# Causal masking of the attention weights: moved from mask matmuls in PSUM before the exponential to selects on the GpSimd engine after it

A Trainium2 kernel in raw Bass, reviewed for correctness before it was run.

## The reference

~~~python
import numpy as np
import jax
import jax.numpy as jnp
def _softmax(x, axis=-1):
    return jax.nn.softmax(x, axis=axis)
def _gelu(x):
    return jax.nn.gelu(x, approximate=True)
def _silu(x):
    return jax.nn.silu(x)
def _sigmoid(x):
    return jax.nn.sigmoid(x)
def _layernorm(x, axis=-1, eps=1e-05):
    m = jnp.mean(x, axis=axis, keepdims=True)
    v = jnp.var(x, axis=axis, keepdims=True)
    return (x - m) / jnp.sqrt(v + eps)
def _scatter_add(tgt, idx, src, axis=0):
    return tgt.at[idx].add(src)
def _segment_sum(src, seg, n):
    return jax.ops.segment_sum(src, seg, n)
kernel_name = 'mk_adaln_d1_jaxref_r8_812131'
def setup_inputs(seed: int=0):
    np.random.seed(seed)
    _w = jnp.asarray
    def _L0_attn_setup():
        import jax, jax.numpy as jnp
        import numpy as np
        DIM = 128
        HEADS = 16
        HEAD_DIM = DIM // HEADS
        def apply_rope(x):
            B, S, H, D = x.shape
            half = D // 2
            freqs = 1.0 / 10000.0 ** (jnp.arange(half, dtype=jnp.float32) / half)
            pos = jnp.arange(S, dtype=jnp.float32)
            angles = pos[:, None] * freqs[None, :]
            sin = jnp.sin(angles)[None, :, None, :]
            cos = jnp.cos(angles)[None, :, None, :]
            x1, x2 = (x[..., :half], x[..., half:])
            return jnp.concatenate([x1 * cos - x2 * sin, x1 * sin + x2 * cos], axis=-1)
        key = jax.random.key(seed)
        ks = jax.random.split(key, 5)
        x = jax.random.normal(ks[0], (2, 256, DIM), dtype=jnp.float32)
        s = 1.0 / np.sqrt(DIM)
        qkv_w = jax.random.uniform(ks[1], (3 * DIM, DIM), minval=-s, maxval=s, dtype=jnp.float32)
        qkv_b = jax.random.uniform(ks[2], (3 * DIM,), minval=-s, maxval=s, dtype=jnp.float32)
        proj_w = jax.random.uniform(ks[3], (DIM, DIM), minval=-s, maxval=s, dtype=jnp.float32)
        proj_b = jax.random.uniform(ks[4], (DIM,), minval=-s, maxval=s, dtype=jnp.float32)
        return {'x': x, 'qkv_w': qkv_w, 'qkv_b': qkv_b, 'proj_w': proj_w, 'proj_b': proj_b}
    _L0_attn_in = _L0_attn_setup()
    def _L0_ffn_setup():
        import jax, jax.numpy as jnp
        import numpy as np
        NUM_EXPERTS = 160
        TOP_K = 8
        ROUTED_SCALE = 2.5
        HIDDEN = 128
        INTER = 64
        key = jax.random.key(seed)
        ks = jax.random.split(key, 7)
        B, S = (1, 256)
        return {'hidden_states': jax.random.normal(ks[0], (B, S, HIDDEN), dtype=jnp.float32), 'router_w': jax.random.normal(ks[1], (NUM_EXPERTS, HIDDEN), dtype=jnp.float32) * 0.02, 'expert_bias': jnp.zeros((NUM_EXPERTS,), dtype=jnp.float32), 'w_gate': jax.random.normal(ks[2], (NUM_EXPERTS, INTER, HIDDEN), dtype=jnp.float32) * 0.02, 'w_down': jax.random.normal(ks[3], (NUM_EXPERTS, HIDDEN, INTER), dtype=jnp.float32) * 0.02, 'w_gate_shared': jax.random.normal(ks[4], (INTER, HIDDEN), dtype=jnp.float32) * 0.02, 'w_down_shared': jax.random.normal(ks[5], (HIDDEN, INTER), dtype=jnp.float32) * 0.02}
    _L0_ffn_in = _L0_ffn_setup()
    _L0_c = _w((lambda *s: np.random.randn(*s).astype(np.float32) * 0.05)(16, 128))
    _L0_wmod = _w((lambda *s: np.random.randn(*s).astype(np.float32) * 0.05)(128, 6 * 128) * 128 ** (-0.5))
    _d = {'L0_attn_x': _L0_attn_in['x'], 'L0_attn_qkv_w': _L0_attn_in['qkv_w'], 'L0_attn_qkv_b': _L0_attn_in['qkv_b'], 'L0_attn_proj_w': _L0_attn_in['proj_w'], 'L0_attn_proj_b': _L0_attn_in['proj_b'], 'L0_ffn_router_w': _L0_ffn_in['router_w'], 'L0_ffn_expert_bias': _L0_ffn_in['expert_bias'], 'L0_ffn_w_gate': _L0_ffn_in['w_gate'], 'L0_ffn_w_down': _L0_ffn_in['w_down'], 'L0_ffn_w_gate_shared': _L0_ffn_in['w_gate_shared'], 'L0_ffn_w_down_shared': _L0_ffn_in['w_down_shared'], 'L0_c': _L0_c, 'L0_wmod': _L0_wmod}
    _x0 = _d['L0_attn_x']
    _d['L0_attn_x'] = jax.random.normal(jax.random.fold_in(jax.random.key(seed), 1), (16, 512, 128), dtype=_x0.dtype)
    del _x0
    return _d
def reference(L0_attn_x, L0_attn_qkv_w, L0_attn_qkv_b, L0_attn_proj_w, L0_attn_proj_b, L0_ffn_router_w, L0_ffn_expert_bias, L0_ffn_w_gate, L0_ffn_w_down, L0_ffn_w_gate_shared, L0_ffn_w_down_shared, L0_c, L0_wmod):
    def _L0_attn_ref(x, qkv_w, qkv_b, proj_w, proj_b):
        import jax, jax.numpy as jnp
        import numpy as np
        DIM = 128
        HEADS = 16
        HEAD_DIM = DIM // HEADS
        def apply_rope(x):
            B, S, H, D = x.shape
            half = D // 2
            freqs = 1.0 / 10000.0 ** (jnp.arange(half, dtype=jnp.float32) / half)
            pos = jnp.arange(S, dtype=jnp.float32)
            angles = pos[:, None] * freqs[None, :]
            sin = jnp.sin(angles)[None, :, None, :]
            cos = jnp.cos(angles)[None, :, None, :]
            x1, x2 = (x[..., :half], x[..., half:])
            return jnp.concatenate([x1 * cos - x2 * sin, x1 * sin + x2 * cos], axis=-1)
        B, S, D = x.shape
        qkv = x @ qkv_w.T + qkv_b
        q, k, v = jnp.split(qkv, 3, axis=-1)
        q = q.reshape(B, S, HEADS, HEAD_DIM)
        k = k.reshape(B, S, HEADS, HEAD_DIM)
        v = v.reshape(B, S, HEADS, HEAD_DIM)
        q = apply_rope(q)
        k = apply_rope(k)
        scale = 1.0 / np.sqrt(HEAD_DIM)
        attn = jnp.einsum('bqhd,bkhd->bhqk', q, k) * scale
        mask = jnp.triu(jnp.ones((S, S), dtype=bool), k=1)
        attn = jnp.where(mask[None, None], -1000000000.0, attn)
        attn = jax.nn.softmax(attn, axis=-1)
        out = jnp.einsum('bhqk,bkhd->bqhd', attn, v).reshape(B, S, D)
        return out @ proj_w.T + proj_b
    def _L0_ffn_ref(hidden_states, router_w, expert_bias, w_gate, w_down, w_gate_shared, w_down_shared):
        import jax, jax.numpy as jnp
        import numpy as np
        NUM_EXPERTS = 160
        TOP_K = 8
        ROUTED_SCALE = 2.5
        HIDDEN = 128
        INTER = 64
        B, S, H = hidden_states.shape
        x = hidden_states.reshape(-1, H)
        T = x.shape[0]
        logits = x @ router_w.T + expert_bias[None, :]
        probs = jax.nn.sigmoid(logits)
        top_w, top_idx = jax.lax.top_k(probs, TOP_K)
        top_w = top_w / (jnp.sum(top_w, axis=-1, keepdims=True) + 1e-09)
        top_w = top_w * ROUTED_SCALE
        combine = jnp.zeros((T, NUM_EXPERTS), dtype=x.dtype)
        combine = combine.at[jnp.arange(T)[:, None], top_idx].set(top_w)
        h1 = jax.nn.silu(jnp.einsum('th,eih->eti', x, w_gate))
        h1w = h1 * combine.T[:, :, None]
        routed = jnp.einsum('eti,ehi->th', h1w, w_down)
        shared = jax.nn.silu(x @ w_gate_shared.T) @ w_down_shared.T
        return (routed + shared).reshape(B, S, H)
    x = L0_attn_x
    mod = (_silu(L0_c) @ L0_wmod).reshape(L0_c.shape[0], 6, 1, -1)
    sa, ca, ga, sb, cb, gb = (mod[:, 0], mod[:, 1], mod[:, 2], mod[:, 3], mod[:, 4], mod[:, 5])
    ga = (2 * (ga >= 0) - 1) * jnp.maximum(jnp.abs(ga), 0.25)
    gb = (2 * (gb >= 0) - 1) * jnp.maximum(jnp.abs(gb), 0.25)
    h = _layernorm(x, axis=-1) * (1 + ca) + sa
    x = x + ga * _L0_attn_ref(h, L0_attn_qkv_w, L0_attn_qkv_b, L0_attn_proj_w, L0_attn_proj_b)
    h = _layernorm(x, axis=-1) * (1 + cb) + sb
    x = x + gb * _L0_ffn_ref(h, L0_ffn_router_w, L0_ffn_expert_bias, L0_ffn_w_gate, L0_ffn_w_down, L0_ffn_w_gate_shared, L0_ffn_w_down_shared)
    return x
_drawn_inputs = setup_inputs
def setup_inputs(seed=0):
    import zlib
    import numpy as np
    out = dict(_drawn_inputs(seed))
    spreads = {'L0_ffn_expert_bias': (0.0, 0.8)}
    factors = {'L0_attn_qkv_w': 5.559,
     'L0_attn_qkv_b': 6.662,
     'L0_attn_proj_w': 4.401,
     'L0_attn_proj_b': 4.331,
     'L0_ffn_router_w': 8.0,
     'L0_ffn_w_gate': 8.0,
     'L0_ffn_w_down': 8.0,
     'L0_ffn_w_gate_shared': 8.0,
     'L0_ffn_w_down_shared': 8.0,
     'L0_c': 3.022,
     'L0_wmod': 2.897}
    for name, (base, spread) in spreads.items():
        noise = np.random.default_rng([zlib.crc32(name.encode()), seed]).standard_normal(out[name].shape)
        drawn = base * np.exp(spread * noise) if base else spread * noise
        out[name] = jnp.asarray(drawn.astype(out[name].dtype))
    for name, factor in factors.items():
        out[name] = (out[name] * factor).astype(out[name].dtype)
    return out
~~~

## The kernel before

This version passed the check below.

Parts that the change does not touch are left out, as marked.

~~~python
from contextlib import ExitStack
import concourse.bass as bass
import concourse.mybir as mybir
from concourse.alu_op_type import AluOpType as ALU
F32, BF16, I32, U32 = mybir.dt.float32, mybir.dt.bfloat16, mybir.dt.int32, mybir.dt.uint32
ACT = mybir.ActivationFunctionType
AX = mybir.AxisListType
P = 128
NB, S, D = 16, 512, 128
NT = S // P
H, HD = 16, 8
NE, TOPK, INTER = 160, 8, 64
NPAGE = NE + NB * S * TOPK // P
GRP = 4
NGRP = NPAGE // GRP
PCOL = -(-NPAGE // P)
SLOTS = 8
MAXROW = 48
Q_RUNS = ((0, (0, 0, 0)), (3, (1, 1)), (5, (2,)))
K_RUNS = ((0, (0, 1, 2)), (3, (0, 1)), (5, (0,)))
EPS = 1e-5
SCALE = 1.0 / HD ** 0.5
NEG = -3.0e38
WROW = INTER + D
TAKEN = float(2 ** 18)
TILES = 8
BPT = 7
BODIES = 4
LONE = NGRP // 4 - BPT * BODIES
class Events:
# ... lines 31 to 36 left out
    def wait(self, eng, name, n):
        wait(eng, self.sem, n * len(self.names) + self.names.index(name) + 1)
def wait(eng, sem, value):
    if value > 0:
        eng.wait_ge(sem, value)
def merge(*streams):
    timed = []
    for order, (steps, start, end, *lag) in enumerate(streams):
        share = (end - start) / len(steps)
        for k, step in enumerate(steps):
            for j, (name, f) in enumerate(step.items()):
                at = start + share * (k + 0.5 + j * (lag[0] if lag else 0.9) / max(len(step) - 1, 1))
                timed.append((at, order, k, j, {name: f}))
    return [t[-1] for t in sorted(timed, key=lambda t: t[:4])]
def run(eng_name, eng, steps):
    for step in steps:
        if eng_name in step:
            step[eng_name](eng)
def build(nc, x, wts, bvec, brow, wexp, wds, const, constb, out):
    with ExitStack() as ctx:
        def sb(name, shape, dt=F32):
            return ctx.enter_context(nc.sbuf_tensor(name, shape, dt))
        def sem(name):
            return ctx.enter_context(nc.semaphore(name))
        qd = nc.dram_tensor("q_stacks", (NB, 2, 64, 8 * S), BF16, kind="Internal").ap()
        kd = nc.dram_tensor("k_stacks", (NB, 2, 64, 8 * S), BF16, kind="Internal").ap()
        pages = nc.dram_tensor("pages", (NPAGE * P, D), F32, kind="Internal").ap()
        results = nc.dram_tensor("results", (NPAGE * P, D), F32, kind="Internal").ap()
        ends_d = nc.dram_tensor("page_ends", (1, NB * NE), F32, kind="Internal").ap()
        table_d = nc.dram_tensor("page_table", (PCOL * P,), I32, kind="Internal").ap()
        nw = wts.shape[1]
        w_all = sb("w_all", [P, nw])
        col = {}
        at = 0
        for name, width in (("wq", D), ("wqr", D), ("wk", D), ("wkr", D), ("wv", D), ("wp", D), ("rw", NE),
                            ("wmod", 6 * D), ("cT", NB), ("wgs", INTER), ("bq", 1), ("bqr", 1), ("bk", 1),
                            ("bkr", 1), ("bp", 1)):
            col[name] = w_all[:, at:at + width]
            at += width
        assert at == nw
        bv_bc = sb("bv_bc", [P, D])
        eb_row = sb("eb_row", [1, NE])
        wds_sb = sb("wds_sb", [INTER, D])
        c_all = sb("c_all", [P, const.shape[1]])
        cosT, sinT = c_all[:, 0:S], c_all[:, S:2 * S]
        ident = c_all[:, 2 * S:2 * S + P]
        iota_e = c_all[:, 2 * S + P:2 * S + P + NE]
        page_no = c_all[:, 2 * S + P + NE:2 * S + P + NE + PCOL]
        cb_all = sb("cb_all", [P, 10 * P], BF16)
        identb, upper, onesb, pick_lo, pick_hi, late = (cb_all[:, i * P:(i + 1) * P] for i in range(6))
        mask_w = cb_all[:, 6 * P:10 * P]
        masked = sb("masked", [P, 2, S], BF16)
        ones_row = sb("ones_row", [1, P])
        zero_row = sb("zero_row", [1, NE])
        zerob = sb("zerob", [P, S], BF16)
        oneb = sb("oneb", [P, S], BF16)
        mhalf = sb("mhalf", [P, NT])
        silu_c = sb("silu_c", [P, NB])
        sig_c = sb("sig_c", [P, NB])
        mod = sb("mod", [P, 6, NB])
        gsign = sb("gsign", [P, 2, NB])
        gabs = sb("gabs", [P, 2, NB])
        gneg = sb("gneg", [P, 2, NB])
        ga_bp = sb("ga_bp", [P, NB])
        xr = sb("xr", [P, NB * NT, D])
        vh = sb("vh", [P, NB, S])
        qm = sb("qm", [P, 2, 2, S], BF16)
        km = sb("km", [P, 2, 2, S], BF16)
        qe = sb("qe", [P, 2, 2, S], BF16)
        ke = sb("ke", [P, 2, 2, S], BF16)
        prob = sb("prob", [P, 20, S])
        v_ext = sb("v_ext", [P, NT, H, 32])
        stat = sb("stat", [P, NT, 6])
# ... lines 110 to 155 left out
        filled = sb("filled", [1, NE], BF16)
        fill = sb("fill", [1, NE])
        total = sb("total", [1, NE])
        total_i = sb("total_i", [1, NE], I32)
# ... lines 160 to 165 left out
        bank = [ctx.enter_context(nc.psum_tensor(f"bank{i}", [P, 512], F32)) for i in range(8)]
        MX, ST, PV, MA, MB = bank[0:2], bank[2:5], bank[5], bank[6], bank[7]
        s_const, s_x, s_zero, s_set, s_zfill, s_rest = (
            sem(n) for n in ("s_const", "s_x", "s_zero", "s_set", "s_zfill", "s_rest"))
        s_modd, s_modp, s_moda = sem("s_modd"), sem("s_modp"), sem("s_moda")
        pre_d = Events(sem("pre_d"), ["stats", "aggr", "var", "xn", "q_a", "q_b", "q", "k_a", "k_b", "k", "v"])
        pre_g = Events(sem("pre_g"), ["rstd", "q_rest", "q_3", "k_rest", "k_3"])
        pre_a = Events(sem("pre_a"), ["hT", "q_1", "q_2", "k_1", "k_2"])
        pre_p = Events(sem("pre_p"), ["T", "q_a", "q_b", "k_a", "k_b", "v"])
        s_store = {"q": sem("s_store_q"), "k": sem("s_store_k")}
        s_mxp, s_mxd = sem("s_mxp"), sem("s_mxd")
        fin_d = Events(sem("fin_d"), ["m1", "rest", "m2", "m3"])
        s_finp, s_fina, s_mstore = sem("s_finp"), sem("s_fina"), sem("s_mstore")
        s_ldm = [sem(f"s_ldm{c}") for c in range(4)]
        s_lde = [sem(f"s_lde{c}") for c in range(4)]
        s_exp, s_exa = sem("s_exp"), sem("s_exa")
        s_pv, s_ov, s_ot, s_rd, s_on, s_vx = (sem(n) for n in ("s_pv", "s_ov", "s_ot", "s_rd", "s_on", "s_vx"))
        post_p = Events(sem("post_p"), ["onT", "proj", "attT", "h2T", "log0", "log1", "cnt", "bc", "z0", "z1", "h2"])
        post_a = Events(sem("post_a"), ["onT", "att", "h2T", "h2T_keep", "log0", "log1", "sig", "bc", "h2"])
        post_d = Events(sem("post_d"), ["x1", "stats", "aggr", "var", "xn", "v8", "i8", "cut", "chosen",
                                        "w1", "w2", "w3", "w4", "w5", "total", "total_i", "full_i", "newp", "endp",
                                        "curd0", "jump0", "jump", "openrow", "filled", "fill", "curd1", "curd2", "cur", "nextp",
                                        "step0", "zs0", "place0", "pos0", "at0", "step1", "zs1", "place1", "pos1", "at1",
                                        "pos_s", "pos_all", "wts", "same"])
        post_g = Events(sem("post_g"), ["rstd", "hit", "four", "two", "wts"])
        s_scat = sem("s_scat")
        s_ends = sem("s_ends")
        s_tab, s_tabd, s_tabp = sem("s_tab"), sem("s_tabd"), sem("s_tabp")
        SETDONE = 9
        def plain_rows(e, n):
            for d, src in ((qd, zerob), (kd, oneb)):
                e.dma_start(d[bass.ds(n, 1), :, MAXROW:64].rearrange("o a r (g t) -> (r g) (o a) t", t=S),
                            src[:, :].rearrange("p (o t) -> p o t", o=1).broadcast_to([P, 2, S])).then_inc(s_rest, 16)
        setup = [
            {"sp": lambda e: [
                e.dma_start(xr[:, 0:NT, :], x[0].rearrange("(t p) d -> p t d", p=P)).then_inc(s_x, 16),
                e.dma_start(w_all[:, :], wts).then_inc(s_const, 16),
                e.dma_start(c_all[:, :], const).then_inc(s_const, 16),
                e.dma_start(cb_all[:, :], constb).then_inc(s_const, 16),
                e.dma_start(bv_bc[:, :], bvec.partition_broadcast(P)).then_inc(s_const, 16),
                e.dma_start(eb_row[:, :], brow).then_inc(s_const, 16),
# ... lines 207 to 210 left out
                e.dma_start(xr[:, NT:2 * NT, :], x[1].rearrange("(t p) d -> p t d", p=P)).then_inc(s_x, 16)]},
            {"pool": lambda e: [
                e.memset(v_ext[:, :, :, :], 0.0).then_inc(s_zero, 1),
                e.wait_ge(s_zero, 1),
                e.memset(v_ext[:, :, :, HD:HD + 1], 1.0).then_inc(s_zero, 1)],
             "dve": lambda e: [
# ... lines 217 to 220 left out
                e.memset(zero_row[:, :], 0.0).then_inc(s_set, 1),
                e.memset(fill[:, :], 0.0).then_inc(s_set, 1),
                e.memset(nextp[:, :], float(NE)).then_inc(s_set, 1),
                e.wait_ge(s_const, 96),
# ... lines 225 to 234 left out
            {"pe": lambda e: [e.wait_ge(s_modd, 3),
                              [e.matmul(MA[:, j * NB:(j + 1) * NB], col["wmod"][:, j * D:(j + 1) * D], silu_c[:, :],
                                        start=True, stop=True) for j in range(6)][-1].then_inc(s_modp, 1)]},
            {"dve": lambda e: [
                e.wait_ge(s_modp, 1),
                e.tensor_copy(mod[:, :, :], MA[:, 0:6 * NB].rearrange("p (j n) -> p j n", n=NB)).then_inc(s_modd, 1),
                e.wait_ge(s_modd, 4),
                e.tensor_scalar(gsign[:, :, :], mod[:, 2::3, :], 0.0, 2.0, ALU.is_ge, ALU.mult).then_inc(s_modd, 1),
                e.tensor_scalar(gneg[:, :, :], mod[:, 2::3, :], -1.0, 0.25, ALU.mult, ALU.max).then_inc(s_modd, 1),
                e.wait_ge(s_modd, 6),
# ... lines 245 to 252 left out
        MODDONE = 10
# ... lines 254 to 257 left out
        def mcol(j, n):
            return mod[:, j, bass.ds(n, 1)]
        def x_loads(first, last):
            return [{"sp": lambda e: e.dma_start(
                xr[:, first * NT:last * NT, :].rearrange("p (n t) d -> p n t d", t=NT),
                x[first:last].rearrange("n (t p) d -> p n t d", p=P)).then_inc(s_x, 16)}]
        ZG = 4
        Z0 = (NE // GRP + S * TOPK // P // GRP) // ZG
        ZN = S * TOPK // P // GRP // ZG
# ... lines 267 to 274 left out
        def pre(n):
# ... lines 276 to 318 left out
            for w, prev in (("q", None), ("k", "q")):
# ... lines 320 to 338 left out
                def turned(e, w=w):
                    pre_d.wait(e, w + "_b", n)
                    pre_g.wait(e, "k_rest" if w == "q" else "q_rest", n - 1 if w == "q" else n)
                    pre_d.done(e.tensor_tensor(full[:, :], rot_a[:, :], rot_b[:, :], ALU.add), w)
                def part1(e, w=w):
# ... lines 344 to 346 left out
                def rest1(e, w=w):
                    pre_a.wait(e, w + "_1", n)
                    pre_g.wait(e, "k_3" if w == "q" else "q_3", n - 1 if w == "q" else n)
                    pre_g.done(e.tensor_tensor(rest[:, :], full[:, :], part[w][:, 0, :], ALU.subtract),
                               w + "_rest")
# ... lines 352 to 358 left out
                def store(e, w=w):
                    pre_g.wait(e, w + "_3", n)
                    stacks = (qd if w == "q" else kd)[bass.ds(n, 1)].rearrange("o a r (g t) -> (o a) r g t", t=S)
                    for first, parts in (Q_RUNS if w == "q" else K_RUNS):
                        m = len(parts)
                        for par in range(2):
                            dst = stacks[par, first * 8:(first + m) * 8].rearrange("(s r) g t -> (r g) s t", s=m)
                            src = part[w][par * 64:(par + 1) * 64, parts[0]:parts[0] + (1 if w == "q" else m), :]
                            e.dma_start(dst, src.broadcast_to([64, m, S]) if w == "q" and m > 1 else src) \
                             .then_inc(s_store[w], 16)
                steps.append({"pe": proj_a, "dve": rope_a})
                steps.append({"pe": proj_b, "dve": rope_b})
                steps.append({"dve": turned, "act": part1, "pool": rest1})
                steps.append({"act": part2, "pool": part3})
                stores.append({"sp": store})
            def v_proj(e):
                pre_d.wait(e, "k_b", n)
                for t in range(NT):
                    last = e.matmul(MA[:, t * P:(t + 1) * P], hT[:, t * P:(t + 1) * P], col["wv"],
                                    start=True, stop=True)
                pre_p.done(last, "v")
            def v_keep(e):
                pre_p.wait(e, "v", n)
                pre_d.done(e.tensor_tensor(
                    vh[:, bass.ds(n, 1), :].rearrange("p o (t d) -> p (o t) d", d=D),
                    MA[:, :].rearrange("p (t d) -> p t d", d=D),
                    bv_bc[:, :].rearrange("p (o d) -> p o d", o=1).broadcast_to([P, NT, D]), ALU.add), "v")
            steps.insert(len(steps) - 1, {"pe": v_proj, "dve": v_keep})
            steps = steps[:8] + stores[0:1] + steps[8:] + stores[1:2]
            return steps
        UNITS = 10
        def unit_half(u, pieces):
            if u >= 8:
                return [(0,) + pieces[2][0], (1,) + pieces[2][1]]
            return [(u // 4,) + p for p in pieces[u % 4 // 2]]
        MAX_PIECES = (((3, 0),), ((2, 0), (0, 3 * P)), ((1, 0), (1, 2 * P)))
        EXP_PIECES = (((0, 0),), ((1, 0), (3, 3 * P)), ((2, 0), (2, 2 * P)))
        def max_loads(n, quads):
            def load(e, c):
                if c == 0:
                    wait(e, s_rest, 32 * (n + 1))
                for w in "qk":
                    wait(e, s_store[w], 16 * 6 * (n + 1))
                wait(e, s_mxp, n * 4 * UNITS + (c - 1) * UNITS)
                e.dma_start(qm[:, c % 2, :, :].rearrange("p h t -> p (h t)"), stack(qd, n, c)).then_inc(s_ldm[c], 16)
                e.dma_start(km[:, c % 2, :, :].rearrange("p h t -> p (h t)"), stack(kd, n, c)).then_inc(s_ldm[c], 16)
            return [{"sp": lambda e, c=c: load(e, c)} for c in quads]
        def max_unit(n, g):
            c, u = divmod(g, UNITS)
            par = 1 - u % 2
            rows_ = slice(64 * par, 64 * par + 64)
            pieces = unit_half(u, MAX_PIECES)
            def begin(e):
                if u == 0:
                    e.wait_ge(s_ldm[c], 32 * (n + 1))
                if g < 2:
                    wait(e, s_fina, n)
                else:
                    wait(e, s_mxd, n * 4 * UNITS + g - 1)
            def product(e, k):
                h, i, c0 = pieces[k]
                last = e.matmul(MX[g % 2][:, c0:c0 + (i + 1) * P], qm[rows_, c % 2, h, i * P:(i + 1) * P],
                                km[rows_, c % 2, h, 0:(i + 1) * P], start=True, stop=True, skip_group_check=True)
                if k == len(pieces) - 1:
                    last.then_inc(s_mxp, 1)
            def reduce(e):
                e.wait_ge(s_mxp, n * 4 * UNITS + g + 1)
                if g == 0:
                    fin_d.wait(e, "rest", n - 1)
                for h, i, c0 in pieces:
                    last = e.tensor_tensor_reduce(
                        out=masked[:, g % 2, c0:c0 + (i + 1) * P], in0=MX[g % 2][:, c0:c0 + (i + 1) * P],
                        in1=mask_w[:, S - (i + 1) * P:S], scale=1.0, scalar=NEG, op0=ALU.add, op1=ALU.max,
                        accum_out=rmax[:, par, 2 * c + h, i:i + 1])
                last.then_inc(s_mxd, 1)
            return begin, product, len(pieces), reduce
        def max_end(n):
            def split(e):
                flat = rmax[:, :, :, :].rearrange("p a h i -> p (a h i)")
                e.wait_ge(s_mxd, (n + 1) * 4 * UNITS)
                wait(e, s_finp, n)
                fin_d.done(e.tensor_scalar(rmax_part[:, 0, :], flat, -1.0, None, ALU.mult), "m1")
# ... lines 441 to 449 left out
            def turn(e):
                fin_d.wait(e, "m3", n)
                for j in range(3):
                    last = e.transpose(mx_b[0:64, j * P:(j + 1) * P], rmax_part[:, j, :], identb)
                last.then_inc(s_finp, 1)
            def keep(e):
                e.wait_ge(s_finp, n + 1)
                wait(e, s_mstore, 32 * n)
                e.activation(rmax_T[:, :], mx_b[0:64, 0:3 * P], ACT.Identity).then_inc(s_fina, 1)
            def store(e):
                wait(e, s_fina, n + 1)
                for par in range(2):
                    dst = qd[bass.ds(n, 1), par].rearrange("o r t -> (o r) t")[MAXROW:MAXROW + 3, :]
                    e.dma_start(dst.rearrange("r (g t) -> g r t", t=P),
                                rmax_T[32 * par:32 * par + 32, :].rearrange("g (r t) -> g r t", t=P)) \
                     .then_inc(s_mstore, 16)
            return split, turn, keep, store
        def stack(d, n, c):
            return d[bass.ds(n, 1)].rearrange("o a r t -> (o a r) t")[:, 2 * c * S:(2 * c + 2) * S]
        def exp_place(h, par, j):
            if j == 2:
                return 8 + par, 2 * P * h
            return (0 if j == 0 else 4) + 2 * h + par, 3 * P if j == 3 else 0
        def exp_loads(n, quads):
            def load(e, c):
                wait(e, s_mstore, 32 * (n + 1))
                wait(e, s_exp, n * 4 * UNITS + (c - 1) * UNITS)
                e.dma_start(qe[:, c % 2, :, :].rearrange("p h t -> p (h t)"), stack(qd, n, c)).then_inc(s_lde[c], 16)
                e.dma_start(ke[:, c % 2, :, :].rearrange("p h t -> p (h t)"), stack(kd, n, c)).then_inc(s_lde[c], 16)
            return [{"sp": lambda e, c=c: load(e, c)} for c in quads]
        def exp_unit(n, g):
            c, u = divmod(g, UNITS)
            par = u % 2
            rows_ = slice(64 * par, 64 * par + 64)
            pieces = unit_half(u, EXP_PIECES)
            prev = 3 if g >= 3 else g + 4 * UNITS - max(k for k in range(4 * UNITS) if k % 3 == g % 3)
            def begin(e):
                if u == 0:
                    e.wait_ge(s_lde[c], 32 * (n + 1))
                wait(e, s_exa, n * 4 * UNITS + g - prev + 1)
            def product(e, k):
                h, j, c0 = pieces[k]
                e.matmul(ST[g % 3][:, c0:c0 + S - j * P], ke[rows_, c % 2, h, j * P:(j + 1) * P],
                         qe[rows_, c % 2, h, j * P:S], start=(k == 0), stop=True, skip_group_check=True)
            def hide(e, pick, at, width):
                m, gap = len(pieces), pieces[-1][2]
                out_ = ST[g % 3][:, 0:width] if m == 1 else \
                    ST[g % 3][:, 0:2 * gap].rearrange("p (m q) -> p m q", m=2)[:, :, 0:width] if 2 * gap <= S else \
                    ST[g % 3][:, 0:S].rearrange("p (m q) -> p m q", q=P)[:, 0::3, 0:width]
                over = late[rows_, at:at + width]
                if m == 2:
                    over = over.rearrange("p (m q) -> p m q", m=1).broadcast_to([P // 2, 2, width])
                return e.matmul(out_, pick[rows_, :], over, start=False, stop=True, skip_group_check=True)
            def step(e, k):
                if k < len(pieces):
                    product(e, k)
                elif k == len(pieces):
                    hide(e, pick_lo, P // 2, P // 2)
                else:
                    hide(e, pick_hi, 0, P).then_inc(s_exp, 1)
            def expo(e):
                e.wait_ge(s_exp, n * 4 * UNITS + g + 1)
                if u == 0:
                    wait(e, s_pv, 4 * n + c - 1)
                slot = (c % 2) * UNITS + exp_place(pieces[0][0], par, pieces[0][1])[0]
                e.activation(prob[:, slot, :], ST[g % 3][:, :], ACT.Exp, scale=SCALE).then_inc(s_exa, 1)
            return begin, step, len(pieces) + 2, expo
        def pair(*units):
            def pe(e):
                for begin, product, _, _ in units:
                    begin(e)
                    product(e, 0)
                for k in range(1, 4):
                    for _, product, n, _ in units:
                        if k < n:
                            product(e, k)
            return pe
        def attend(q):
            n, c = divmod(q, 4)
            def vx(e):
                wait(e, s_pv, 4 * (n - 1) + c + 1)
                if n == 0:
                    e.wait_ge(s_zero, 2)
                pre_d.wait(e, "v", n)
                e.activation(v_ext[:, :, 4 * c:4 * c + 4, 0:HD],
                             vh[:, bass.ds(n, 1), :].rearrange("p o (t h d) -> p (o t) h d", t=NT, d=HD)
                             [:, :, 4 * c:4 * c + 4, :], ACT.Identity).then_inc(s_vx, 1)
            def product(e, j):
                if j == 0:
                    e.wait_ge(s_exa, n * 4 * UNITS + (c + 1) * UNITS)
                    e.wait_ge(s_vx, 4 * n + c + 1)
                    wait(e, s_on, 4 * n + c)
                for g in range(4):
                    u, c0 = exp_place(g // 2, g % 2, j)
                    last = e.matmul(PV[32 * g:32 * g + 32, j * P:S], v_ext[:, j, 4 * c + g, :],
                                    prob[:, (c % 2) * UNITS + u, c0:c0 + S - j * P],
                                    start=(j == 0), stop=(j == NT - 1), skip_group_check=True)
                if j == NT - 1:
                    last.then_inc(s_pv, 1)
            def take(e):
                e.wait_ge(s_pv, 4 * n + c + 1)
                wait(e, s_ot, 4 * n + c - 1)
                e.activation(oT[:, c % 2, :], PV[:, :], ACT.Identity).then_inc(s_ov, 1)
            def turn(e):
                e.wait_ge(s_ov, 4 * n + c + 1)
# ... lines 555 to 557 left out
            def norm(e):
# ... lines 559 to 565 left out
                e.tensor_tensor(onorm[:, :, 32 * c:32 * c + 32].rearrange("p t (g d) -> p t g d", g=4),
                                heads[:, :, :, 0:HD],
                                rden[:, :, :].rearrange("p t (g o) -> p t g o", o=1)
                                .broadcast_to([P, NT, 4, HD]), ALU.mult).then_inc(s_on, 1)
            return [{"act": vx}] + [{"pe": lambda e, j=j: product(e, j)} for j in range(NT)] \
                + [{"act": take}, {}, {"pe": turn, "dve": norm}]
        LEAD = 2
        def core(i):
            nm = i + 1 if 0 <= i + 1 < NB else None
            steps = []
            todo_m = list(range(4 * UNITS)) if nm is not None else []
            todo_e = [(q, u) for q in range(4 * i - 1, 4 * i + 3) if 0 <= q < 4 * NB for u in range(UNITS)]
            alone = max(len(todo_m) - len(todo_e), LEAD)
            split, turn, keep, store = max_end(nm) if nm is not None else (None,) * 4
            while todo_m or todo_e:
                gm, ge = [], []
                if todo_m and (not todo_e or len(todo_m) > 4 * UNITS - alone):
                    gm, todo_m = todo_m[:2], todo_m[2:]
                elif todo_m:
                    gm, todo_m, ge, todo_e = todo_m[:1], todo_m[1:], todo_e[:1], todo_e[1:]
                else:
                    ge, todo_e = todo_e[:2], todo_e[2:]
                units_m = [max_unit(nm, g) for g in gm]
                units_e = [exp_unit(q // 4, q % 4 * UNITS + u) for q, u in ge]
                step = {"pe": pair(*units_m, *units_e)}
                if units_m:
                    step["dve"] = lambda e, us=units_m: [u[3](e) for u in us]
                if units_e:
                    step["act"] = lambda e, us=units_e: [u[3](e) for u in us]
                steps.append(step)
                for g in gm:
                    if g in (UNITS + 1, 2 * UNITS + 1):
                        steps.extend(max_loads(nm, [g // UNITS + 1]))
                if gm and not todo_m:
                    steps.append({"dve": split})
                for q, u in ge:
                    if q > 0 and u >= 1 and u - 1 < len(attend(q - 1)):
                        steps.append(attend(q - 1)[u - 1])
            if nm is not None:
                steps.append({"pe": turn, "act": keep, "sp": store})
            if i == NB:
                steps += attend(4 * NB - 1)
            return steps
        def scatter(e, n, t, k):
            if t == 0 and k == 0:
                post_d.wait(e, "pos_s", n)
                post_a.wait(e, "h2", n)
                wait(e, s_zfill, 16 * (Z0 + ZN * n))
            e.indirect_dma_start(
                out=pages, in_=h2[:, t, :], in_offset=None,
                out_offset=bass.IndirectOffsetOnAxis(ap=pos_s[:, t * TOPK + k:t * TOPK + k + 1], axis=0),
            ).then_inc(s_scat, 16)
        def over_rank(a):
            return a[:, :, :].rearrange("p t (k o) -> p t k o", o=1).broadcast_to([P, NT, TOPK, TOPK])
        def over_place(a):
            return a[:, :, :].rearrange("p t (o k) -> p t o k", o=1).broadcast_to([P, NT, TOPK, TOPK])
        def post(n):
            steps = []
            P_, A_, D_, G_ = post_p, post_a, post_d, post_g
# ... lines 625 to 635 left out
            def proj(e):
                A_.wait(e, "onT", n)
                P_.done(e.matmul(MB[:, :], col["wp"], onT, start=True, stop=True), "proj")
            def gate(e):
                P_.wait(e, "proj", n)
# ... lines 641 to 687 left out
            for half in range(2):
                def route(e, half=half):
                    A_.wait(e, "h2T_keep" if half == 0 else "log0", n)
                    for k in range(2):
                        t = 2 * half + k
# ... lines 693 to 799 left out
            for half in range(2):
                def rank(e, half=half):
# ... lines 802 to 811 left out
                    P_.done(last, f"z{half}")
                def where(e, half=half):
                    z = MB[:, 0:2 * NE].rearrange("p (t k) -> p t k", k=NE)
                    wide = [page_bc[:, a:a + 1, :].broadcast_to([P, 2, NE]) for a in range(2)]
# ... lines 816 to 823 left out
                    D_.done(e.tensor_tensor(place[:, :, :], place[:, :, :], step_p[:, :, :], ALU.add), f"place{half}")
                def pick(e, half=half):
                    D_.wait(e, f"place{half}", n)
                    for k in range(2):
# ... lines 828 to 875 left out
        HALF, SHARE = 16, 18
# ... lines 877 to 925 left out
        LAST = NB - 1
        table = [
# ... lines 928 to 952 left out
            {"sp": lambda e: [
                e.wait_ge(s_tabd, 7),
                e.dma_start(table_d.rearrange("(c p) -> p c", p=P), table_i[:, :],
                            allow_slow_non_contiguous=True).then_inc(s_tab, 16),
                e.wait_ge(s_tab, 32),
                e.dma_start(tab[:, :], table_d.rearrange("(o c) -> o c", o=1)).then_inc(s_tab, 16),
# ... lines 959 to 964 left out
        def gate_step(q):
# ... lines 966 to 974 left out
            def mm(e):
# ... lines 976 to 980 left out
                e.matmul(MB[:, :], ones_sq, diag4.rearrange("p a d -> p (a d)"),
                         start=True, stop=True).then_inc(s_gbp, 1)
            def take(e):
                if q == 0:
# ... lines 985 to 992 left out
        def shared():
            steps = []
            for n in range(NB):
                b = n % 2
                def up(e, n=n, b=b):
                    if n == 0:
                        e.wait_ge(s_fina, NB)
                    wait(e, s_sha, n - 1)
                    e.matmul(bank[2 * b][0:INTER, :], col["wgs"], vh[:, n, :], start=True, stop=True).then_inc(s_shu, 1)
                def act(e, n=n, b=b):
                    e.wait_ge(s_shu, n + 1)
# ... lines 1004 to 1012 left out
                def add(e, n=n, b=b):
# ... lines 1014 to 1017 left out
                    e.tensor_tensor(sh_tmp[b].rearrange("p (t d) -> p t d", d=D),
                                    bank[2 * b + 1][:, :].rearrange("p (t d) -> p t d", d=D),
                                    gb_bc[:, n:n + 1, :].broadcast_to([P, NT, D]), ALU.mult).then_inc(s_shg, 1)
                    e.wait_ge(s_shg, n + 1)
                    e.tensor_tensor(seq(n), seq(n), sh_tmp[b].rearrange("p (t d) -> p t d", d=D), ALU.add) \
# ... lines 1023 to 1026 left out
        TX, GT, YP = bank[0:2], bank[2:4], [bank[4:6], bank[6:8]]
# ... lines 1028 to 1051 left out
        def y_store(e, k, g):
            G = 4 * k + g
# ... lines 1054 to 1056 left out
        def b_steps(k, which):
            steps = []
            for g in which:
                G = 4 * k + g
# ... lines 1061 to 1067 left out
                def xt(e, G=G, g=g):
                    e.wait_ge(s_T, G + 1)
                    wait(e, s_G, G - 1)
                    e.tensor_copy(x_T[g % 2], TX[g % 2][:, :]).then_inc(s_XT, 1)
                def gate(e, G=G - 1, g=(g - 1) % 4, loads=k + 1 if g >= 1 else k):
                    e.wait_ge(s_XT, G + 1)
                    e.wait_ge(s_wl[g], 16 * GRP * loads)
# ... lines 1075 to 1085 left out
                def down(e, G=G - 2, g=(g - 2) % 4):
# ... lines 1087 to 1094 left out
                    last.then_inc(s_Y, 1)
                def y_out(e, par, s_mine, G=G - 2, g=(g - 2) % 4, stores=k if g >= 2 else k - 1):
                    e.wait_ge(s_Y, G + 1)
                    wait(e, s_ys[g], 16 * stores)
# ... lines 1099 to 1218 left out
        block.sync(program("sp"))
        block.gpsimd(program("pool"))
        block.tensor(program("pe"))
        block.vector(program("dve"))
        block.scalar(program("act"))
def kernel(L0_attn_x, L0_attn_qkv_w, L0_attn_qkv_b, L0_attn_proj_w, L0_attn_proj_b, L0_ffn_router_w,
           L0_ffn_expert_bias, L0_ffn_w_gate, L0_ffn_w_down, L0_ffn_w_gate_shared, L0_ffn_w_down_shared,
           L0_c, L0_wmod):
    import ml_dtypes
    import numpy as np
    import concourse.bacc as bacc
    from concourse.bass_utils import run_bass_kernel_spmd
    a = lambda v: np.asarray(v)
    qkv_w, qkv_b = a(L0_attn_qkv_w), a(L0_attn_qkv_b)
    h2, par, d = np.arange(8), np.arange(2), np.arange(HD)
    order = ((2 * h2[None, None, :] + par[:, None, None]) * HD + d[None, :, None]).reshape(-1)
    turned = ((2 * h2[None, None, :] + par[:, None, None]) * HD + ((d + HD // 2) % HD)[None, :, None]).reshape(-1)
    wq, wk, wv = qkv_w[0:D], qkv_w[D:2 * D], qkv_w[2 * D:3 * D]
    bq, bk, bv = qkv_b[0:D], qkv_b[D:2 * D], qkv_b[2 * D:3 * D]
    wts = np.concatenate([
        wq[order].T, wq[turned].T, wk[order].T, wk[turned].T, wv.T, a(L0_attn_proj_w).T, a(L0_ffn_router_w).T,
        a(L0_wmod), a(L0_c).T, a(L0_ffn_w_gate_shared).T, bq[order][:, None], bq[turned][:, None],
        bk[order][:, None], bk[turned][:, None], a(L0_attn_proj_b)[:, None]], axis=1)
    wg, wd = a(L0_ffn_w_gate).transpose(0, 2, 1), a(L0_ffn_w_down).transpose(0, 2, 1)
    wexp = np.concatenate([wg, np.concatenate([wd, wd], axis=1)], axis=2).reshape(NE * P, WROW)
    freqs = (1.0 / 10000.0 ** (np.arange(HD // 2, dtype=np.float32) / np.float32(HD // 2))).astype(np.float32)
    angle = np.arange(S, dtype=np.float32)[:, None] * freqs[None, :]
    dd = order % HD
    cos = np.cos(angle).astype(np.float32).T[dd % (HD // 2)]
    sin = np.sin(angle).astype(np.float32).T[dd % (HD // 2)] * np.where(dd < HD // 2, -1.0, 1.0)[:, None]
    page_no = np.arange(PCOL)[None, :] * P + np.arange(P)[:, None]
    const = np.concatenate([cos, sin, np.eye(P), np.tile(np.arange(NE), (P, 1)), page_no], axis=1).astype(np.float32)
    r, c = np.arange(P)[:, None], np.arange(P)[None, :]
    pick_lo = np.tile(np.eye(P // 2, P), (2, 1))
    late = np.where((P // 2 + np.arange(P // 2))[:, None] > np.arange(P)[None, :], -1e9, 0.0)
    constb = np.concatenate([np.eye(P), (r < c) + TAKEN * (r == c), np.ones((P, P)), pick_lo, np.roll(pick_lo, P // 2, axis=1), np.tile(late, (2, 1)),
                             np.zeros((P, S - P)),
                             np.where(c > r, -1e9, 0.0)], axis=1).astype(ml_dtypes.bfloat16)
    arrays = {"x": a(L0_attn_x), "wts": wts, "bvec": bv, "brow": a(L0_ffn_expert_bias)[None, :],
              "wexp": wexp, "wds": a(L0_ffn_w_down_shared).T, "const": const, "constb": constb}
    arrays = {k: np.ascontiguousarray(v) for k, v in arrays.items()}
    nc = bacc.Bacc("TRN2", target_bir_lowering=False, num_devices=1)
    ins = [nc.dram_tensor(k, v.shape, mybir.dt.from_np(v.dtype), kind="ExternalInput").ap()
           for k, v in arrays.items()]
    out = nc.dram_tensor("out", (NB, S, D), F32, kind="ExternalOutput").ap()
    build(nc, *ins, out)
    return run_bass_kernel_spmd(nc, [arrays], core_ids=[0]).results[0]["out"]
~~~

## The change

The tensor engine should no longer spend two extra matmuls per score unit on adding the causal mask. The scores go through the exponential unmasked, and three `affine_select` instructions per group of four heads then zero the upper triangle of every diagonal block in `prob` on the Pool engine. The j=1 and j=3 pieces swap columns so that their diagonal blocks lie side by side in columns 0 to 2P. A new semaphore `s_hid` releases the value matmuls, and attention moves one unit later to give Pool time.

~~~diff
--- before.py
+++ after.py
@@ -81,11 +81,11 @@
         cosT, sinT = c_all[:, 0:S], c_all[:, S:2 * S]
         ident = c_all[:, 2 * S:2 * S + P]
         iota_e = c_all[:, 2 * S + P:2 * S + P + NE]
         page_no = c_all[:, 2 * S + P + NE:2 * S + P + NE + PCOL]
-        cb_all = sb("cb_all", [P, 10 * P], BF16)
-        identb, upper, onesb, pick_lo, pick_hi, late = (cb_all[:, i * P:(i + 1) * P] for i in range(6))
-        mask_w = cb_all[:, 6 * P:10 * P]
+        cb_all = sb("cb_all", [P, 7 * P], BF16)
+        identb, upper, onesb = (cb_all[:, i * P:(i + 1) * P] for i in range(3))
+        mask_w = cb_all[:, 3 * P:7 * P]
         masked = sb("masked", [P, 2, S], BF16)
         ones_row = sb("ones_row", [1, P])
         zero_row = sb("zero_row", [1, NE])
         zerob = sb("zerob", [P, S], BF16)
@@ -177,9 +177,9 @@
         fin_d = Events(sem("fin_d"), ["m1", "rest", "m2", "m3"])
         s_finp, s_fina, s_mstore = sem("s_finp"), sem("s_fina"), sem("s_mstore")
         s_ldm = [sem(f"s_ldm{c}") for c in range(4)]
         s_lde = [sem(f"s_lde{c}") for c in range(4)]
-        s_exp, s_exa = sem("s_exp"), sem("s_exa")
+        s_exp, s_exa, s_hid = sem("s_exp"), sem("s_exa"), sem("s_hid")
         s_pv, s_ov, s_ot, s_rd, s_on, s_vx = (sem(n) for n in ("s_pv", "s_ov", "s_ot", "s_rd", "s_on", "s_vx"))
         post_p = Events(sem("post_p"), ["onT", "proj", "attT", "h2T", "log0", "log1", "cnt", "bc", "z0", "z1", "h2"])
         post_a = Events(sem("post_a"), ["onT", "att", "h2T", "h2T_keep", "log0", "log1", "sig", "bc", "h2"])
         post_d = Events(sem("post_d"), ["x1", "stats", "aggr", "var", "xn", "v8", "i8", "cut", "chosen",
@@ -391,9 +391,9 @@
             if u >= 8:
                 return [(0,) + pieces[2][0], (1,) + pieces[2][1]]
             return [(u // 4,) + p for p in pieces[u % 4 // 2]]
         MAX_PIECES = (((3, 0),), ((2, 0), (0, 3 * P)), ((1, 0), (1, 2 * P)))
-        EXP_PIECES = (((0, 0),), ((1, 0), (3, 3 * P)), ((2, 0), (2, 2 * P)))
+        EXP_PIECES = (((0, 0),), ((1, P), (3, 0)), ((2, 0), (2, 2 * P)))
         def max_loads(n, quads):
             def load(e, c):
                 if c == 0:
                     wait(e, s_rest, 32 * (n + 1))
@@ -468,9 +468,9 @@
             return d[bass.ds(n, 1)].rearrange("o a r t -> (o a r) t")[:, 2 * c * S:(2 * c + 2) * S]
         def exp_place(h, par, j):
             if j == 2:
                 return 8 + par, 2 * P * h
-            return (0 if j == 0 else 4) + 2 * h + par, 3 * P if j == 3 else 0
+            return (0 if j == 0 else 4) + 2 * h + par, P if j == 1 else 0
         def exp_loads(n, quads):
             def load(e, c):
                 wait(e, s_mstore, 32 * (n + 1))
                 wait(e, s_exp, n * 4 * UNITS + (c - 1) * UNITS)
@@ -488,39 +488,35 @@
                     e.wait_ge(s_lde[c], 32 * (n + 1))
                 wait(e, s_exa, n * 4 * UNITS + g - prev + 1)
             def product(e, k):
                 h, j, c0 = pieces[k]
-                e.matmul(ST[g % 3][:, c0:c0 + S - j * P], ke[rows_, c % 2, h, j * P:(j + 1) * P],
-                         qe[rows_, c % 2, h, j * P:S], start=(k == 0), stop=True, skip_group_check=True)
-            def hide(e, pick, at, width):
-                m, gap = len(pieces), pieces[-1][2]
-                out_ = ST[g % 3][:, 0:width] if m == 1 else \
-                    ST[g % 3][:, 0:2 * gap].rearrange("p (m q) -> p m q", m=2)[:, :, 0:width] if 2 * gap <= S else \
-                    ST[g % 3][:, 0:S].rearrange("p (m q) -> p m q", q=P)[:, 0::3, 0:width]
-                over = late[rows_, at:at + width]
-                if m == 2:
-                    over = over.rearrange("p (m q) -> p m q", m=1).broadcast_to([P // 2, 2, width])
-                return e.matmul(out_, pick[rows_, :], over, start=False, stop=True, skip_group_check=True)
-            def step(e, k):
-                if k < len(pieces):
-                    product(e, k)
-                elif k == len(pieces):
-                    hide(e, pick_lo, P // 2, P // 2)
-                else:
-                    hide(e, pick_hi, 0, P).then_inc(s_exp, 1)
+                last = e.matmul(ST[g % 3][:, c0:c0 + S - j * P], ke[rows_, c % 2, h, j * P:(j + 1) * P],
+                                qe[rows_, c % 2, h, j * P:S], start=True, stop=True, skip_group_check=True)
+                if k == len(pieces) - 1:
+                    last.then_inc(s_exp, 1)
             def expo(e):
                 e.wait_ge(s_exp, n * 4 * UNITS + g + 1)
                 if u == 0:
                     wait(e, s_pv, 4 * n + c - 1)
                 slot = (c % 2) * UNITS + exp_place(pieces[0][0], par, pieces[0][1])[0]
                 e.activation(prob[:, slot, :], ST[g % 3][:, :], ACT.Exp, scale=SCALE).then_inc(s_exa, 1)
-            return begin, step, len(pieces) + 2, expo
+            return begin, product, len(pieces), expo
+        def hide(q, stage):
+            n, c = divmod(q, 4)
+            first = (c % 2) * UNITS
+            blocks = (prob[:, first:first + 4, 0:P], prob[:, first + 4:first + 8, 0:2 * P],
+                      prob[:, first + 8:first + 10, :].rearrange("p a (m q) -> p (a m) q", m=2)[:, :, 0:P])[stage]
+            def select(e):
+                e.wait_ge(s_exa, n * 4 * UNITS + c * UNITS + (6, 8, 10)[stage])
+                e.affine_select(out=blocks, in_=blocks, pattern=[[0, (4, 8, 4)[stage]], [1, P]],
+                                compare_op=ALU.is_ge, fill=0.0, base=0, channel_multiplier=-1).then_inc(s_hid, 1)
+            return {"pool": select}
         def pair(*units):
             def pe(e):
                 for begin, product, _, _ in units:
                     begin(e)
                     product(e, 0)
-                for k in range(1, 4):
+                for k in range(1, 2):
                     for _, product, n, _ in units:
                         if k < n:
                             product(e, k)
             return pe
@@ -534,10 +530,10 @@
                 e.activation(v_ext[:, :, 4 * c:4 * c + 4, 0:HD],
                              vh[:, bass.ds(n, 1), :].rearrange("p o (t h d) -> p (o t) h d", t=NT, d=HD)
                              [:, :, 4 * c:4 * c + 4, :], ACT.Identity).then_inc(s_vx, 1)
             def product(e, j):
+                e.wait_ge(s_hid, 3 * (4 * n + c) + (1, 2, 3, 3)[j])
                 if j == 0:
-                    e.wait_ge(s_exa, n * 4 * UNITS + (c + 1) * UNITS)
                     e.wait_ge(s_vx, 4 * n + c + 1)
                     wait(e, s_on, 4 * n + c)
                 for g in range(4):
                     u, c0 = exp_place(g // 2, g % 2, j)
@@ -598,10 +594,12 @@
                         steps.extend(max_loads(nm, [g // UNITS + 1]))
                 if gm and not todo_m:
                     steps.append({"dve": split})
                 for q, u in ge:
-                    if q > 0 and u >= 1 and u - 1 < len(attend(q - 1)):
-                        steps.append(attend(q - 1)[u - 1])
+                    if u in (5, 7, 9):
+                        steps.append(hide(q, (u - 5) // 2))
+                    if q > 0 and u >= 2 and u - 2 < len(attend(q - 1)):
+                        steps.append(attend(q - 1)[u - 2])
             if nm is not None:
                 steps.append({"pe": turn, "act": keep, "sp": store})
             if i == NB:
                 steps += attend(4 * NB - 1)
@@ -1248,12 +1246,9 @@
     sin = np.sin(angle).astype(np.float32).T[dd % (HD // 2)] * np.where(dd < HD // 2, -1.0, 1.0)[:, None]
     page_no = np.arange(PCOL)[None, :] * P + np.arange(P)[:, None]
     const = np.concatenate([cos, sin, np.eye(P), np.tile(np.arange(NE), (P, 1)), page_no], axis=1).astype(np.float32)
     r, c = np.arange(P)[:, None], np.arange(P)[None, :]
-    pick_lo = np.tile(np.eye(P // 2, P), (2, 1))
-    late = np.where((P // 2 + np.arange(P // 2))[:, None] > np.arange(P)[None, :], -1e9, 0.0)
-    constb = np.concatenate([np.eye(P), (r < c) + TAKEN * (r == c), np.ones((P, P)), pick_lo, np.roll(pick_lo, P // 2, axis=1), np.tile(late, (2, 1)),
-                             np.zeros((P, S - P)),
+    constb = np.concatenate([np.eye(P), (r < c) + TAKEN * (r == c), np.ones((P, P)), np.zeros((P, S - P)),
                              np.where(c > r, -1e9, 0.0)], axis=1).astype(ml_dtypes.bfloat16)
     arrays = {"x": a(L0_attn_x), "wts": wts, "bvec": bv, "brow": a(L0_ffn_expert_bias)[None, :],
               "wexp": wexp, "wds": a(L0_ffn_w_down_shared).T, "const": const, "constb": constb}
     arrays = {k: np.ascontiguousarray(v) for k, v in arrays.items()}
~~~

## The check

The check is the build for the chip, then a run in the instruction-level simulator with its race detector on. The run must end, and the outputs must be finite and agree with the reference within bounds. The ways it can end:

A. it passes
B. a data race: two accesses to the same memory (SBUF, PSUM or DRAM) that nothing orders, a PSUM bank conflict among them
C. a semaphore race: a wait that different increments can meet, or an increment or clear that is not ordered with a wait and can change what the wait sees
D. deadlock or hang: instructions wait on each other for ever, whether the build finds the cycle, the simulator stops, or the run times out
E. NaN or inf turns up in an output or on the way
F. wrong values: finite, but they differ from the reference by more than the check allows
G. a read of memory that was never written or still holds another tile's data, or an access out of bounds
H. the build refuses the kernel: no space, an operand or instruction that the hardware rules do not allow, or a check of the builder such as low-precision accumulation
I. the chip stops the program with an error

## The review, before the run

**Layout.** `EXP_PIECES` puts j=1 at P..4P and j=3 at 0..P. `exp_place` returns the same columns (`P if j == 1 else 0`). All three unit kinds still fill 512 columns of `ST`, so `expo` reads nothing unwritten. The diagonal blocks are columns 0:P of slots 0–3, 0:2P of slots 4–7, and 0:P and 2P:3P of slots 8–9. The three `blocks` views name exactly these.

**Mask direction.** Keys are on partitions and queries on the free axis. The select value is q − p with `is_ge`, so key ≤ query is kept. This agrees with the removed `late` table.

**PSUM flags.** Both pieces now use `start=True` in one bank. By the Trainium skill's PSUM page, a starting matmul clears written bits over the bank but not data. Nothing accumulates afterwards, and `max_unit` already uses this pattern.

**s_exa to Pool.** Slots 0–3 come from units 0, 1, 4, 5; slots 4–7 from 2, 3, 6, 7; slots 8–9 from 8, 9. The waits at 6, 8 and 10 cover them. ACT runs units in order.

**s_hid to PE.** There are three increments per quad, all on Pool in order. The wait is `3 * (4 * n + c) + (1, 2, 3, 3)[j]`. j=1 and j=3 read slots 4–7, j=2 reads 8–9. Each wait covers its stage and, through Pool, the exponentials. Dropping PE's direct `s_exa` wait therefore loses no order.

**Reuse of prob.** `expo` at u=0 waits `s_pv` ≥ q−1. Attend(q−2) raised that only after all its selects, so ACT cannot overwrite a slot that Pool still edits.

**s_exp.** There is still one increment per unit, on the last product. The `qe`/`ke` reload waits are unchanged. `range(1, 2)` is enough because no unit has more than two pieces.

**Constants.** `constb` is P+P+P+3P+P = 7P, matching `cb_all`; `mask_w` is its last 4P.

**Attend steps.** Eight steps at u−2 fit u=2..9. The last quad is finished in `core(NB)` after its own three selects.

**Schedule.** A usual core grows from 76 to 88 steps. The last `turn` of attend(4i−1) moves from step 36 (0.480 of the core) to step 44 (0.506), and its `norm` moves to about 0.516. If `post` were merged to start before 0.506, PE would wait for `s_on` ahead of its own `turn` and hang. The old `core(15)` already had `turn` at 0.490 and `norm` at 0.508, so a start near 0.5 is plausible, and its first PE entry lands half a share later. The merge call is not shown.

**Select operand.** Stage 1 gives pattern [8, 128] for a [4, 256] view. The 1024 elements agree in number and order. Only a strict shape test would refuse it.

**Numerics, the place that deserves the least trust.** The row maximum covers causal keys only, while the exponential now also sees later keys of the diagonal block. With the scaled weights, q and k entries have deviation about 3.2, so a query's logits have deviation about 3.6·|q|/3.2, typically 10. Query 0 has only its own score as maximum. The largest of 127 later keys is typically 30 to 40 above it, below the 88.7 where fp32 overflows. Across 256 sequence-head pairs, the chance of one beyond 88.7 is roughly one in ten. A select would replace even an inf by 0, but a finiteness check on intermediates would object. Later blocks have at least 128 keys in the maximum and are safe.

Pool cannot reach PSUM, but `prob` is SBUF. In-place selects have no cross-partition dependence.

Chances: A 0.69, B 0.03, C 0.01, D 0.09, E 0.07, F 0.03, G 0.01, H 0.06, I 0.01.

Forecast: A

## The result

The version produced NaN or inf.

~~~text
NonfiniteError: dt.float32@bank2_set:[[512, 128], [1, 512]]_acted has 15 nonfinite elements, 0.02288818359375%
~~~

## Why

**The fault.** The change moves the causal mask behind the exponential, but the row maximum still covers only causal keys.

In `max_unit`, the reduction adds `mask_w` (`np.where(c > r, -1e9, 0.0)`) before the maximum. The later keys of a diagonal block therefore never enter `rmax`. That maximum is stored with the q stacks, negated, and taken off through the score matmul. An unmasked score reaches the activation as score minus causal maximum, times `SCALE`.

Before the change, `hide` added `late` (−1e9 above the diagonal) into `ST` with `start=False`. Every exponent was then about zero at most. Now `e.activation(prob[:, slot, :], ST[g % 3][:, :], ACT.Exp, scale=SCALE)` reads the raw products. A hidden key may lie above the causal maximum by any amount, and nothing bounds it. In fp32, exp overflows once the exponent passes about 88.7.

**The sizes.** q and k entries have a deviation of about 5.559/√3 ≈ 3.2. Scaled scores therefore have a deviation near 10, and more for a query with large |q| or a head whose weights line up. Early queries are the most exposed, since query 0 has its own score as its whole maximum. If that score is strongly negative, several of its 127 hidden keys can pass 88.7 at once.

**The message.** `bank2` is `ST[0]`, because `ST` is `bank[2:5]`, and `_acted` fits the activation's result. The view `[[512, 128], [1, 512]]` is a whole unit of 65,536 elements, of which 15 is 0.0229 %. The count fits a few overflowed exponentials. Causal entries cannot overflow, since the maximum covers them.

The objection comes at the activation, before Pool's `affine_select` writes 0.0 over those places. The select comes too late for this check.

**What plays no part.** The column swap in `EXP_PIECES` and `exp_place`, the smaller `constb`, the `s_hid` counts, the later attend steps and the two `start=True` pieces in one bank do not cause this.

**Repair.** None is shown. The smallest one the evidence supports is to mask before the exponential again. That means restoring `pick_lo`, `pick_hi`, `late`, the `hide` matmuls with `start=(k == 0)`, and the old placement. That is the version before, which passed; it cures the fault. Keeping the new placement and putting equivalent mask matmuls ahead of `expo` should also do (not run), provided the products go back to `start=(k == 0)`: with two `start=True` pieces the second clears the first's written bits, and a mask matmul with `start=False` would overwrite the first piece instead of adding to it.

Two other ideas are weaker, and neither was run. A constant negative bias in the exponential only buys headroom. Taking the maximum over hidden keys too would drive the causal weights of such a row towards underflow, and with them the denominator.

**Not settled.** The output does not say which sequence, head or query overflowed, whether the 15 elements share a query, whether later diagonal blocks overflow as well, or whether another part of the change would fail once this is cured.

## On a chip

For this fault, probably only the checker objects: by the code, each infinity lies above the diagonal, where the `affine_select` with `fill=0.0` replaces it before any value matmul reads `prob`. That holds only if the select writes the fill instead of multiplying by zero; nothing shown settles this, and if it multiplied, the output would hold NaN.

## The review in hindsight

The review named the cause and called it the least trusted place, but chose A. It saw that the maximum "covers causal keys only", gave the 88.7 limit, and said that "a finiteness check on intermediates would object".

The step that let the fault through is resting on an estimate: "Across 256 sequence-head pairs, the chance of one beyond 88.7 is roughly one in ten." One run does not show that figure to be wrong, but its working is not given. It counts one early query per head. The review lets the spread grow with |q|; how a head's q and k weights line up can widen it further. Queries 1, 2 and onward, with only a few keys in their maximum, add further draws.

"Later blocks have at least 128 keys in the maximum and are safe" is likewise a likelihood, not a bound. The final 0.07 for E is even below the review's own one in ten.

The code shows the exposure before any run: `mask_w` goes into the maximum, no mask goes into `ST` before `ACT.Exp`, and no line shown limits the exponent. The factor `'L0_attn_qkv_w': 5.559` makes the scores large. That suspicion was left to chance and not closed by a line.

## What to carry to other kernels

When a mask moves from before an exponential to after it, check what bounds the exponent of every element the exponential now reads, not only of those that survive the mask. Widening the subtracted maximum over masked elements is not a free cure: it can push the surviving weights, and their sum, towards underflow. Ask for a bound set by a line of code; an estimate from typical inputs is not one, above all for rows whose maximum covers few elements. A later select may clean the final values, but a check on intermediates sees the overflow first.
